# A change to a kernel

A Trainium2 kernel in raw Bass. Each change is traced through the code before it is run; then its result is given, and at the end why.

## The inputs

The reference program's inputs, by name, type and shape:

~~~text
L0_attn_x: float32 [2, 1024, 128]
L0_attn_W_attn: float32 [128, 384]
L0_attn_b_attn: float32 [384]
L0_attn_W_proj: float32 [128, 128]
L0_attn_b_proj: float32 [128]
L0_ffn_weight: float32 [128, 128]
L0_ffn_ln_gamma: float32 [128]
L0_ffn_ln_beta: float32 [128]
L1_attn_Wq: float32 [1024, 128]
L1_attn_Wk: float32 [256, 128]
L1_attn_Wv: float32 [256, 128]
L1_attn_Wo: float32 [128, 1024]
L1_ffn_W_lin: float32 [128, 128]
L1_ffn_b_lin: float32 [128]
L1_ffn_gate_w: float32 [8, 128]
L1_ffn_left: float32 [8, 128, 4]
L1_ffn_right: float32 [8, 4, 128]
~~~

## The kernel

This version passes the check below. Parts that the changes do not touch are left out, as marked.

~~~python
from contextlib import ExitStack
import concourse.bass as bass
from concourse import mybir
F32 = mybir.dt.float32
BF16 = mybir.dt.bfloat16
ALU = mybir.AluOpType
ACT = mybir.ActivationFunctionType
AX = mybir.AxisListType
P = 128
B, T, C = 2, 1024, 128
NT = B * T // P
TPB = T // P
SPAN = 512
NSPAN = B * T // SPAN
TPS = SPAN // P
# ... lines 16 to 20 left out
ALIBI_ROWS = 4
PRODUCTS = [(0, 0), (0, 1), (0, 2), (1, 0), (1, 1), (2, 0)]
MAX_K = ALIBI_ROWS + len(PRODUCTS) * D0
EXP_K = MAX_K + 3
HALF = P // 2
PAIRS = GH // 2
STRIP = 32
H1, KV1, D1 = 16, 4, 64
HPG = H1 // KV1
# ... lines 30 to 37 stand in the diff
WCOLS = {}
_at = 0
for _name, _n in [("ident", P), ("attn", 3 * C), ("bq", 1), ("bk", 1), ("bv", 1), ("lng", 1), ("lnb", 1),
                  ("bproj", 1), ("ffn0", C), ("proj", C), ("q1", H1 * D1),
                  ("k1", KV1 * D1), ("v1", KV1 * D1), ("wo1", QT * C), ("lin1", C),
                  ("gl1", GL), ("blin", 1)]:
    WCOLS[_name] = (_at, _at + _n)
    _at += _n
NW = _at
# ... lines 47 to 53 stand in the diff
NC_ = _at
UNITS = [(0, [(0, 0, 512)]), (0, [(1, 1, 384), (3, 3, 128)]), (0, [(2, 2, 256)]),
         (1, [(0, 4, 512)]), (1, [(1, 4, 512)]), (1, [(2, 4, 512)]), (1, [(3, 4, 512)]),
         (1, [(4, 4, 512)]), (1, [(5, 5, 384), (7, 7, 128)]), (1, [(6, 6, 256)])]
# ... lines 58 to 60 left out
ORDER = [(0, 1, 3, 2), (6, 7, 5, 4)]
# ... lines 62 to 66 left out
ROW = [6, 8]
ROWS_AT = [0, 6 * TPS]
PLACE = {0: (3, 6), 1: (11, 1), 2: (22, 1), 3: (27, 9), 4: (32, 1), 5: (37, 1), 6: (41, 1), 7: (48, 1), 8: (28, 1)}
# ... lines 70 to 125 left out
def build(nc, x, w, wright, consts, alibi_q, alibi_k, masks, chosen, out):
    alibi_q, alibi_k, masks, chosen = (v.bitcast(BF16) for v in (alibi_q, alibi_k, masks, chosen))
    with ExitStack() as ctx:
        def sb(name, shape, dt=F32, c=ctx):
            return c.enter_context(nc.sbuf_tensor(name, shape, dt))
        def sem(name):
            return ctx.enter_context(nc.semaphore(name))
        PS = ctx.enter_context(nc.psum_tensor("PS", [P, 8, 512], F32))
# ... lines 134 to 137 left out
        W = {n: w_sb[:, a:b] for n, (a, b) in WCOLS.items()}
        K = {n: c_sb[:, a:b] for n, (a, b) in CCOLS.items()}
        xn = sb("xn", [P, NT, C])
        xnT = sb("xnT", [P, B * T])
# ... lines 142 to 177 left out
        l1 = ExitStack()
        faded = xn[:, 0:QT // 2, :].rearrange("p (k o) (q e) -> p (k o q) e", k=QT // 2, q=2)
        twT = xn[0:E1 * R1, TPB:NT, :].rearrange("p (s n) c -> p s (n c)", s=2)
        oT = sb("oT", [P, 2, QT, SPAN], F32, l1)
        fT = sb("fT", [P, SPAN], F32, l1)
        vdec = sb("vdec", [P, 2, KV1, HPG, D1], F32, l1)
        vk = sb("vk", [P, 2, 2 * KV1 * D1], F32, l1)
        sm = sb("sm", [P, 4, SPAN], F32, l1)
        by_sin = sb("by_sin", [P, SIN_SLOTS, SPAN], F32, l1)
        turned = sb("turned", [P, TURN_SLOTS, SPAN], F32, l1)
        qr = sb("qr", [P, 2, QT, SPAN], F32, l1)
# ... lines 189 to 195 stand in the diff
            taken[0] += n * c
            return spare[:, taken[0] - n * c:taken[0]].rearrange("p (n c) -> p n c", n=n)
        gl_sb, ex = of_spare(TPS, GL), of_spare(TPS, E1)
        sc = of_spare(TPS, 2 * E1)
        kept, top, col = of_spare(TPS, 2 * E1), of_spare(TPS, 8), of_spare(3, TPS)
        shift1 = of_spare(1, TPB)[:, 0, :]
        tw = w_sb[:, WCOLS["attn"][0]:WCOLS["attn"][0] + NT * E1 * R1].rearrange("p (n c) -> p n c", n=NT)
        q_scr = nc.dram_tensor("q_scr", [B, H0, MAX_K, T], BF16, kind="Internal").ap()
# ... lines 204 to 239 left out
        s_glx = sem("s_glx"); s_ex = sem("s_ex"); s_tw = sem("s_tw"); s_shift = sem("s_shift")
        s_zero = sem("s_zero")
        s_pj, s_pj_free = sem("s_pj"), sem("s_pj_free")
# ... lines 243 to 249 stand in the diff
        s_state, s_faded = sem("s_state"), sem("s_faded")
        s_o, s_oT = sem("s_o"), sem("s_oT")
        RA, RD = [], []
        FIRST = range(NSPAN // B)
        SECOND = range(NSPAN // B, NSPAN)
        UB = [("v", i) for i in FIRST] + [("bias", 0)] + [("xnT", i) for i in SECOND]
        UB += [(name, i) for i in SECOND for name in "qk"] + [("v", i) for i in SECOND]
        UB_EARLY = ITEM_AT_TURN - UB_FROM
        UB_AT = {n: k for k, n in enumerate(UB)}
# ... lines 259 to 280 left out
        GATE_CHUNK = 1
        Z = [("vk", 0)]
        for c in range(NCH):
            i, ch = divmod(c, TPS)
# ... lines 285 to 290 left out
            if ch == 1:
                PJ.append(("gl", i))
            if c == GATE_CHUNK:
                Z += [("xn1T", j) for j in SECOND]
            if c + 1 < NCH:
                Z.append(("vk", c + 1))
        Z += [("twT", NSPAN - 1), ("out", NSPAN - 1)]
# ... lines 298 to 311 stand in the diff
            i, m = divmod(n, PROJ)
            engine.wait_ge(s_kr, 2 * i + min(m, 2))
            if QT * i + max(m - 2, 0):
                engine.wait_ge(s_qr, QT * i + max(m - 2, 0))
        A_at = {n: i for i, n in enumerate(RA)}
        D_at = {n: i for i, n in enumerate(RD)}
# ... lines 318 to 321 left out
        def _(sp):
# ... lines 323 to 332 left out
            for b in range(B):
                sp.dma_start(q_scr[b, :, 0:ALIBI_ROWS, :], alibi_q).then_inc(s_scr_fixed, 16)
                for r0, r1, k0 in ((0, ALIBI_ROWS, 0), (MAX_K, EXP_K, ALIBI_ROWS)):
                    rows = alibi_k[k0:k0 + r1 - r0].rearrange("(o r) t -> o r t", o=1)
                    sp.dma_start(k_scr[b, :, r0:r1, :], rows.broadcast_to([H0, r1 - r0, T])).then_inc(s_scr_fixed, 16)
            def store_parts(b):
                for a in range(3):
                    for n in range(2):
                        sp.wait_ge(s_part[a], NSPAN * b + n + 3)
                        for j, product in enumerate(PRODUCTS):
                            if product[n] == a:
                                at = ALIBI_ROWS + D0 * j
                                sp.dma_start((q_scr, k_scr)[n][b, :, at:at + D0, :], parts[b][:, n, a, :]).then_inc(s_scr[b], 16)
            def load_ops(n):
# ... lines 347 to 354 left out
                for odd in range(2):
                    for op, scr, rows in ((q_op, q_scr, MAX_K), (k_op, k_scr, EXP_K)):
                        src = scr[b, GH * g + odd:GH * g + GH:2, :, :].rearrange("h r t -> r h t")
                        sp.dma_start(op[rows_of(odd, rows), slot, :, :], src).then_inc(s_op[slot], 16)
            def load_m(n, half):
# ... lines 360 to 362 left out
                for h in range(GH):
                    at = rows_of(h, 0).start + MAX_K
# ... lines 365 to 398 left out
            for c in range(NCH):
                i, ch = divmod(c, TPS)
# ... lines 401 to 406 left out
        def _(pe):
            mm, tr = nc.tensor.matmul, nc.tensor.transpose
# ... lines 409 to 436 left out
            def item(k):
# ... lines 438 to 451 left out
                elif kind == "max":
# ... lines 453 to 460 left out
                    for t, (i, j, nb, at) in enumerate(ROUNDS[r]):
                        for odd in range(2):
                            rows = rows_of(odd, MAX_K)
                            last = mm(PS[:, ring + odd, P * at:P * (at + nb)], q_op[rows, slot, pair, P * i:P * i + P],
                                      k_op[rows, slot, pair, P * j:P * (j + nb)], start=(t == 0), stop=(r not in DIAGONALS),
                                      skip_group_check=True)
# ... lines 467 to 510 left out
                else:
                    pe.wait_ge(s_mpart, 2 * n + u + 1)
                    o = PS[0:3 * GH, ring, :].bitcast(BF16)
                    for i in range(TPS):
                        at = ORDER[u][i] - TPS * u
                        last = tr(o[:, P * at:P * at + P], mpart[:, TPS * u + i, :, :].rearrange("p h a -> p (h a)"), ident_b)
                    last.then_inc(s_item, 1)
            def scores(s, heads):
# ... lines 519 to 526 left out
                at = 0
                for j, i0, nn in UNITS[u][1]:
                    for h in heads:
                        rows = rows_of(h, EXP_K)
# ... lines 531 to 535 left out
            def pv(s):
# ... lines 537 to 543 left out
                at = 0
# ... lines 545 to 552 left out
            def unit_b(k, part):
# ... lines 554 to 556 left out
                ps = PS[:, k % 3, :]
                tiles = range(TPS // 2 * part, TPS // 2 * (part + 1))
# ... lines 559 to 610 left out
            def turn_heads(i, g):
                b, half = divmod(i, 2)
                ps = unit_d(("yt", i, g))
# ... lines 614 to 617 left out
            def outputs_turned(i):
                ps = unit_a(("yT", i))
# ... lines 620 to 623 left out
            def project(i):
                ps = unit_a(("proj", i))
                mm(ps, wq_c[:, :], xn2T[:, SPAN * i:SPAN * i + SPAN], start=True, stop=False)
                pe.wait_ge(freeA, A_at[("yT", i)] + 1)
                mm(ps, W["proj"], yT[:, i % 2, :], start=False, stop=True).then_inc(fillA, 1)
            def back(i):
                pe.wait_ge(freeA, A_at[("proj", i)] + 1)
                ps = unit_d(("back", i))
# ... lines 632 to 639 left out
            def bank7(name):
                k = Z_at[name]
                if k:
                    pe.wait_ge(s_zf, k)
                return PS[:, 7, :]
            def project1(i, ms):
                if i == NSPAN:
                    return
                for m in ms:
                    w = W["k1"][:, P * m:P * m + P] if m < 2 else W["q1"][:, P * (m - 2):P * (m - 2) + P]
                    mm(bank01(("p", i, m)), w, xnT[:, SPAN * i:SPAN * i + SPAN], start=True, stop=True).then_inc(s_pj, 1)
            def chunk_vk(c):
                if c == NCH:
                    return
                i, ch = divmod(c, TPS)
                ps = bank7(("vk", c))
                mm(ps[:, 0:KV1 * D1], xnT[:, P * c:P * c + P], W["v1"], start=True, stop=True)
                pe.wait_ge(s_kr, 2 * (i + 1))
# ... lines 658 to 718 stand in the diff
                cs = slice(SPAN * i, SPAN * i + SPAN)
                mm(ps, W["lin1"], xnT[:, cs], start=True, stop=False)
                pe.wait_ge(s_zf, Z_at[("twT", i)] + 1)
                mm(ps, right_sb[:, :], twT[:, i % 2, :], start=False, stop=False)
                pe.wait_ge(s_oT, 2 * TPS * (i + 1))
                for kt in range(QT):
                    last = mm(ps, W["wo1"][:, C * kt:C * kt + C], oT[:, i % 2, kt, :], start=False, stop=(kt == QT - 1))
                last.then_inc(s_z, 1)
            def span_back(i):
                ps = bank01(("back", i))
                pe.wait_ge(s_zf, Z_at[("out", i)] + 1)
                for j in range(TPS):
                    last = tr(ps[:, P * j:P * j + P], fT[:, P * j:P * j + P], W["ident"])
                last.then_inc(s_pj, 1)
            def turn_late(i):
                ps = bank7(("xn1T", i))
# ... lines 735 to 738 left out
            def gate(i):
                ps = bank01(("gl", i))
                if i in SECOND:
                    pe.wait_ge(s_zf, Z_at[("xn1T", i)] + 1)
# ... lines 743 to 746 left out
            def turn_weighted(i):
                ps = bank7(("twT", i))
# ... lines 749 to 761 left out
            pe.wait_ge(freeD, len(RD))
            pe.wait_ge(s_zero, 1)
            chunk_vk(0)
# ... lines 765 to 771 stand in the diff
                    span_out(i - 1)
# ... lines 773 to 792 stand in the diff
        @block.vector
        def _(v):
            n_dve = [0]
# ... lines 796 to 805 left out
            def moments(b, eps, load=False):
                tiles = range(TPB * b, TPB * b + TPB)
# ... lines 808 to 817 left out
            def normalise(b, turn):
                v.wait_ge(s_std, turn + 1)
                t = slice(TPB * b, TPB * b + TPB)
                link(vec.reciprocal(rstd[:, t], rstd[:, t]))
                for i in range(TPB * b, TPB * b + TPB):
                    vec.tensor_scalar(xn[:, i, :], x_sb[:, i, :], mv[:, i, 0:1], rstd[:, i:i + 1],
                                      ALU.subtract, ALU.mult).then_inc(s_xn, 1)
# ... lines 825 to 837 left out
            vec.tensor_scalar(W["attn"][:, 0:C], W["attn"][:, 0:C], float(D0) ** -0.5, None, ALU.mult).then_inc(s_wq, 1)
            vec.tensor_scalar(small[:, 7:8], W["bq"], float(D0) ** -0.5, None, ALU.mult).then_inc(s_wq, 1)
# ... lines 840 to 882 left out
            def item(k):
# ... lines 884 to 889 left out
                if kind == "max":
                    pair, r = MAX_OF[u]
                    of_pair = slice(2 * pair, 2 * pair + 2)
                    at, step = PLACE[r]
# ... lines 894 to 921 left out
            def maxima(n, half, k):
# ... lines 923 to 927 left out
                rows = pmax[:, :, ROWS_AT[half]:ROWS_AT[half] + ROW[half] * TPS]
# ... lines 929 to 931 left out
            def normalise_heads(i, g, ps):
                ps = ps.rearrange("p (m w) -> p m w", w=STRIP)
# ... lines 934 to 994 left out
            def gate_products(i):
# ... lines 996 to 1000 left out
                vec.tensor_tensor(tw[:, TPS * i:TPS * i + TPS, :].rearrange("p n (e r) -> p n e r", r=R1),
                                  gl_sb[:, :, E1:].rearrange("p n (e r) -> p n e r", r=R1),
                                  kept[:, :, 0:E1].rearrange("p n (e o) -> p n e o", o=1).broadcast_to([P, TPS, E1, R1]),
                                  ALU.mult).then_inc(s_tw, 1)
                v.wait_ge(s_tw, i + 1)
            def scales_of_norm():
# ... lines 1007 to 1009 left out
                vec.scalar_tensor_tensor(out=shift1, in0=mv[:, t, 0], scalar=-1.0, in1=rstd[:, t],
                                         op0=ALU.mult, op1=ALU.mult).then_inc(s_shift, 1)
            def rope(i, ms):
                if i == NSPAN:
                    return
                for m in ms:
                    n = PROJ * i + m
                    k = PJ_at[("p", i, m)]
                    v.wait_ge(s_pj, k + 1)
# ... lines 1019 to 1025 stand in the diff
                    if n >= SIN_SLOTS:
                        q, slot = divmod(n - SIN_SLOTS, TURN_SLOTS)
# ... lines 1028 to 1058 stand in the diff
            def span_back(i):
                k = PJ_at[("back", i)]
                v.wait_ge(s_pj, k + 1)
                xs = x_sb[:, TPS * i:TPS * i + TPS, :]
                vec.tensor_tensor(xs, PS[:, k % 2, :].rearrange("p (n c) -> p n c", n=TPS), xs, ALU.add).then_inc(s_pj_free, 1)
            after_attention()
            v.wait_ge(s_zero, 1)
            for c in range(NCH):
                i, ch = divmod(c, TPS)
                f = PROJ_OF[ch]
# ... lines 1069 to 1085 stand in the diff
                if ch == 1:
                    gate_logits(i)
                if ch == 2:
                    gate_weights(i)
                if ch == 3:
# ... lines 1091 to 1093 left out
        def _(a):
            sca = nc.scalar
# ... lines 1096 to 1099 left out
            def root(turn, dst=rstd, tiles=range(NT)):
                a.wait_ge(s_var, turn + 1)
                part_ = slice(tiles[0], tiles[-1] + 1)
                sca.activation(dst[:, part_], std[:, part_], ACT.Sqrt).then_inc(s_std, 1)
            bias = (small[:, 7:8], W["bk"])
            def second(m):
                a.wait_ge(s_left, m + 1)
                sca.copy(part_of(m, 1), rest[:, m % NSPAN, :]).then_inc(s_part[1], 1)
            root(0, tiles=range(TPB))
            for i in FIRST:
                a.wait_ge(s_xt_ps, i + 1)
                sca.copy(xnT[:, SPAN * i:SPAN * i + SPAN], PS[:, i, :]).then_inc(s_xt, 1)
            a.wait_ge(s_front, 16)
            a.wait_ge(s_wq, 2)
            for m in range(NSPAN):
                a.wait_ge(s_qk, m + 1)
                sca.activation(part_of(m, 0), PS[:, FRONT_BANK[m], :], ACT.Identity, bias=bias[m % 2]).then_inc(s_part[0], 1)
# ... lines 1117 to 1120 left out
            def item(k):
# ... lines 1122 to 1126 left out
                if kind == "prep":
                    pair, o = divmod(u, 2)
                    sca.copy(ops[o][:, 0, pair, :], PS[:, ring:ring + 2, :].rearrange("p a t -> p (a t)")).then_inc(s_used[k % 2], 1)
# ... lines 1130 to 1138 left out
            for k, (name, i) in enumerate(UB):
# ... lines 1140 to 1142 left out
                ps = PS[:, k % 3, :]
                if name == "xnT":
                    sca.copy(xnT[:, SPAN * i:SPAN * i + SPAN], ps).then_inc(s_unit_used, 1)
                elif name == "bias":
                    sca.activation(small[:, 8:9], ps[:, 0:1], ACT.Identity, bias=W["bproj"]).then_inc(s_unit_used, 1)
                elif name == "v":
                    a.wait_ge(s_vaug, 2)
                    sca.copy(vaug[:, TPS * i:TPS * i + TPS, :, 0:D0],
                             ps.rearrange("p (n h d) -> p n h d", n=TPS, d=D0)).then_inc(s_unit_used, 1)
                else:
                    m = 2 * i + "qk".index(name)
                    a.wait_ge(s_part[2], NSPAN)
                    sca.activation(rest[:, m - NSPAN, :], ps, ACT.Identity, bias=bias[m % 2]).then_inc(s_unit_used, 1)
                    a.wait_ge(s_unit_used, k + 1)
                    sca.copy(part_of(m, 0), rest[:, m - NSPAN, :]).then_inc(s_part[0], 1)
            def acc(s):
                n, u = divmod(s, NU)
                if u in (2, 9):
# ... lines 1161 to 1164 left out
                    sca.copy(yacc[:, n, SPAN * half:SPAN * half + SPAN], PS[:, 7, :]).then_inc(s_acc, 1)
            for s in range(NSTEP + 1):
# ... lines 1167 to 1182 left out
                if s == LN1_STEP:
                    root(B + 1, tiles=range(TPB))
            for i in SECOND:
                sca.copy(yT[:, i % 2, :], wait_a(("yT", i))).then_inc(freeA, 1)
                sca.activation(sT[:, i % 2, :], wait_a(("proj", i)), ACT.Identity, bias=small[:, 8:9]).then_inc(freeA, 1)
            a.wait_ge(s_big, 48)
            def chunk_vk(c):
                if c == NCH:
                    return
# ... lines 1192 to 1211 stand in the diff
                if i:
                    a.wait_ge(s_pj, PJ_at[("back", i - 1)] + 1)
                sca.activation(fT[:, :], PS[:, 7, :], ACT.Identity, bias=W["blin"]).then_inc(s_zf, 1)
            def bank7_to(name, dst, rows=P):
                a.wait_ge(s_z, Z_at[name] + 1)
                sca.copy(dst, PS[0:rows, 7, :]).then_inc(s_zf, 1)
            def weighted(i):
# ... lines 1219 to 1234 stand in the diff
                    sca.copy(oT[:, i % 2, HPG * pr:HPG * pr + HPG, P * ch:P * ch + P],
                             PS[:, 4 + pr, :].rearrange("p (k t) -> p k t", k=HPG)).then_inc(s_oT, 1)
                if c == GATE_CHUNK - 1:
                    root(B + 2, tiles=range(TPB, NT))
# ... lines 1239 to 1246 stand in the diff
                        sca.activation(xn[:, j, :], x_sb[:, j, :], ACT.Identity, bias=shift1[:, j - TPB:j - TPB + 1],
                                       scale=rstd[:, j:j + 1]).then_inc(s_xn, 1)
            weighted(NSPAN - 1)
            span_out(NSPAN - 1)
        @block.gpsimd
        def _(g_):
            po = nc.gpsimd
            po.memset(vaug[:, :, :, :], 0.0).then_inc(s_vaug, 1)
            g_.wait_ge(s_vaug, 1)
            po.memset(vaug[:, :, :, D0:D0 + 1], 1.0).then_inc(s_vaug, 1)
            po.memset(pmax[:, :, :], -3.0e38).then_inc(s_pads, 1)
            po.memset(ones[:, :], 1.0).then_inc(s_pads, 1)
            def left(m):
                g_.wait_ge(s_part[0], m + 1)
                po.tensor_tensor(rest[:, m - NSPAN, :], rest[:, m - NSPAN, :], part_of(m, 0), ALU.subtract).then_inc(s_left, 1)
            def third(m):
                g_.wait_ge(s_part[1], m + 1)
                g_.wait_ge(s_left, m + 1)
                po.tensor_tensor(part_of(m, 2), rest[:, m - NSPAN, :], part_of(m, 1), ALU.subtract).then_inc(s_part[2], 1)
            n_split = [0]
            def split_maxima(n, half):
                def link(ins):
                    n_split[0] += 1
                    ins.then_inc(s_split, 1)
                    g_.wait_ge(s_split, n_split[0])
                tiles = slice(TPS * half, TPS * half + TPS)
                mp = mpart[:, tiles, :, :].rearrange("p i h a -> p h i a")
                whole, left0, left1 = rmax[:, :, tiles], rleft[:, 0, :, tiles], rleft[:, 1, :, tiles]
                g_.wait_ge(s_rmax, 2 * n + half + 1)
# ... lines 1276 to 1281 left out
                po.tensor_copy(mp[:, :, :, 2], left1).then_inc(s_mpart, 1)
# ... lines 1283 to 1286 left out
            def normalise_again(j):
                if j == 0:
                    g_.wait_ge(s_rstd2, 1)
                    g_.wait_ge(s_unit, UB_AT["xnT", SECOND[-1]] + 1)
                po.tensor_scalar(xn[:, j, :], xn[:, j, :], rstd2[:, j:j + 1], None, ALU.mult).then_inc(s_xn2, 1)
            for s in range(NSTEP):
# ... lines 1293 to 1296 left out
                at = 0
                for j, i0, nn in UNITS[s % NU][1]:
                    if i0 == j:
                        if at == 0:
                            g_.wait_ge(s_exp, GH * (s + 1))
                        blk = prob[:, s % P_SLOTS, :, at:at + P]
                        po.affine_select(out=blk, in_=blk, compare_op=ALU.is_ge, fill=0.0, base=0,
                                         pattern=[[0, GH], [1, P]], channel_multiplier=-1).then_inc(s_tri, 1)
                    at += nn
                split_at(s)
                if X2_STEP <= s < X2_STEP + NT:
                    normalise_again(s - X2_STEP)
                if 0 < s <= NSPAN:
# ... lines 1310 to 1316 stand in the diff
                for m in ms:
                    n = PROJ * i + m
                    g_.wait_ge(s_turned[n % TURN_SLOTS], 32 * (n // TURN_SLOTS + 1))
# ... lines 1320 to 1350 stand in the diff
def _out_heads():
    tiles = _tile_heads()
    tiles[HPG:] = tiles[HPG:, ::-1]
    return tiles.reshape(-1)
def _layer_1_constants():
    import numpy as np
    inv = 1.0 / 10000.0 ** (np.arange(0, D1, 2, dtype=np.float64) / D1)
    angle = np.outer(inv, np.arange(T, dtype=np.float64))
    cos = np.tile(np.repeat(np.cos(angle), 2, axis=0), (2, 1))
    sin = np.sin(angle)
# ... lines 1361 to 1372 stand in the diff
    import numpy as np
    bf = lambda v: (v.astype(np.float32).view(np.uint32) >> 16).astype(np.uint16)
    t = np.arange(T)
    coarse, fine = t // 4 * 4, t % 4
    one = np.ones(T)
    k_rows = np.stack([coarse, fine, one, one, one, one, one])
    q_rows = np.stack([[s * one, s * one, -s * coarse, -s * fine] for s in 0.5 ** np.arange(1, H0 + 1)])
    row = np.arange(P)
    masks = np.stack([np.eye(P), np.where(row[None, :] > row[:, None], -1e30, 0.0)], axis=1)
    chosen = np.zeros((P, 2, PAIRS, 4, P))
    for h in range(GH):
        pair, at = h // 2, HALF * (h % 2)
# ... lines 1385 to 1396 left out
    return bf(q_rows), bf(k_rows), bf(masks), bf(np.concatenate([chosen.reshape(P, -1), fixed], axis=1))
def kernel(**inputs):
    import numpy as np
    import concourse.bacc as bacc
    from concourse.bass_utils import run_bass_kernel_spmd
    a = {k: np.asarray(v) for k, v in inputs.items()}
    wq, wk, wv, wo = (a["L1_attn_" + n] for n in ("Wq", "Wk", "Wv", "Wo"))
    def paired(wt, heads):
        return wt.reshape(heads, 2, D1 // 2, C).transpose(0, 2, 1, 3).reshape(heads * D1, C)
    heads = _tile_heads().reshape(-1)
    by_tile = lambda wt: wt.reshape(H1, D1, -1)[heads].reshape(H1 * D1, -1)
    col = lambda v: v.reshape(C, 1)
    parts = {
        "ident": np.eye(P, dtype=np.float32), "attn": a["L0_attn_W_attn"], "proj": a["L0_attn_W_proj"], "ffn0": a["L0_ffn_weight"],
        "q1": by_tile(paired(wq, H1)).T, "k1": paired(wk, KV1).T, "v1": wv.T,
        "wo1": wo.T.reshape(H1, D1, C)[_out_heads()].reshape(QT, P, C).transpose(1, 0, 2).reshape(P, QT * C),
        "lin1": a["L1_ffn_W_lin"].T,
        "gl1": np.concatenate([a["L1_ffn_gate_w"].T, a["L1_ffn_left"].transpose(1, 0, 2).reshape(C, E1 * R1)], axis=1),
        "bq": col(a["L0_attn_b_attn"][:C]), "bk": col(a["L0_attn_b_attn"][C:2 * C]),
        "bproj": col(a["L0_attn_b_proj"]), "lng": col(a["L0_ffn_ln_gamma"]), "lnb": col(a["L0_ffn_ln_beta"]),
        "blin": col(a["L1_ffn_b_lin"]), "bv": col(a["L0_attn_b_attn"][2 * C:]),
    }
    q_rows, k_rows, masks, chosen = _layer_0_constants()
    arrays = {
        "x_dram": np.ascontiguousarray(a["L0_attn_x"].reshape(B * T, C)),
        "w_dram": np.ascontiguousarray(np.concatenate([parts[n] for n in WCOLS], axis=1)),
        "right_dram": np.ascontiguousarray(a["L1_ffn_right"].reshape(E1 * R1, C)),
# ... lines 1424 to 1431 left out
~~~

## The check

Each version is built for the chip and then run in the instruction-level simulator with its race detector on. The run must end, and the outputs must be finite and agree with the reference within bounds. A version can fail by a data race, a semaphore race, a deadlock, NaN or inf, wrong values, a read of memory that it has not written, or a refusal by the build. The simulator fills memory that was never written with NaN and refuses most reads of bytes that still belong to an earlier tile.

## Change 1, to the kernel above

~~~diff
--- before.py
+++ after.py
@@ -30,8 +30,9 @@
 QT = H1 * D1 // P
 NCH = B * T // P
 PROJ = 2 + QT
+SUB, SPB = P // 2, 2 * TPB
+STATES = 3
 PROJ_OF = [range(0, 4), range(4, 8), range(8, PROJ), range(0)]
-V_BY_ACT = 0
 SIN_SLOTS, TURN_SLOTS = 3, 4
 E1, R1, TOPK = 8, 4, 2
 GL = E1 + E1 * R1
@@ -47,7 +48,7 @@
 FRONT, MID = WCOLS["bv"][0], WCOLS["q1"][0]
 CCOLS = {}
 _at = 0
-for _name, _n in [("cos", T), ("sin", T), ("decay", H1 * P), ("qdec", QT * P), ("kdec", H1),
+for _name, _n in [("cos", T), ("sin", T), ("decay", H1 * D1), ("qdec", QT * P), ("kdec", H1),
                   ("blkdec", QT)]:
     CCOLS[_name] = (_at, _at + _n)
     _at += _n
@@ -189,7 +190,7 @@
         kr = sb("kr", [P, 2, 2, SPAN], F32, l1)
         apart = sb("apart", [P, 6 * T], F32, l1)
         qd = sb("qd", [P, 2, QT, P], F32, l1)
-        state = sb("state", [P, 2, QT, D1], F32, l1)
+        state = sb("state", [P, STATES, QT, D1], F32, l1)
         l1.close()
         spare, taken = apart[:, :], [0]
         def of_spare(n, c):
@@ -243,7 +244,7 @@
         s_turned = [sem(f"s_turned{i}") for i in range(TURN_SLOTS)]
         s_qr = sem("s_qr"); s_kr = sem("s_kr");
         s_z, s_zf = sem("s_z"), sem("s_zf")
-        s_vd, s_vd_a = sem("s_vd"), sem("s_vd_a")
+        s_vd = sem("s_vd")
         s_qd = sem("s_qd")
         s_sc, s_sm = sem("s_sc"), sem("s_sm")
         s_kv = sem("s_kv")
@@ -298,14 +299,12 @@
         PJ.append(("back", NSPAN - 1))
         PJ_at = {n: k for k, n in enumerate(PJ)}
         Z_at = {n: k for k, n in enumerate(Z)}
-        def sums(c):
-            return c - c // TPB
-        def later(c):
-            return c - (c + TPB - 1) // TPB
-        def fades(c):
-            return c - (c + TPB - 1) // TPB - c // TPB
-        def states(c):
-            return sums(c)
+        def states(u):
+            return u - u // SPB
+        def fades(u):
+            return u - u // SPB - (u + 1) // SPB
+        def half_of(s):
+            return slice(SUB * s, SUB * s + SUB)
         def bank_a(k):
             return 2 + k % 2, 2
         def wait_rotated(engine, n):
@@ -658,61 +657,65 @@
                 for pr in range(2):
                     last = tr(ps[:, KV1 * D1 + P * pr:KV1 * D1 + P * pr + P], kr[:, i % 2, pr, P * ch:P * ch + P], W["ident"])
                 last.then_inc(s_z, 1)
-            def score_pair(c, pr):
-                m = KV1 * c + 2 * pr
-                if m >= 2:
-                    pe.wait_ge(s_sm, m)
+            def scores1(c):
+                if c:
+                    pe.wait_ge(s_sm, 2 * c)
+                    pe.wait_ge(s_state, states(2 * c))
                 i, ch = divmod(c, TPS)
-                t = slice(P * ch, P * ch + P)
-                if ch == 0:
-                    pe.wait_ge(s_kr, 2 * (i + 1))
-                    pe.wait_ge(s_qr, QT * i + HPG * (pr + 1))
-                tiles = slice(HPG * pr, HPG * pr + HPG)
-                for q in range(2):
-                    rows = slice(D1 * q, D1 * q + D1)
-                    mm(PS[:, 2 + q, :].rearrange("p (a t) -> p a t", a=HPG), kr[rows, i % 2, pr, t],
-                       qr[rows, i % 2, tiles, t], start=True, stop=True).then_inc(s_sc, 1)
+                for pr in range(2):
+                    if ch == 0:
+                        pe.wait_ge(s_kr, 2 * (i + 1))
+                        pe.wait_ge(s_qr, QT * i + HPG * (pr + 1))
+                    for s in range(2):
+                        t = slice(P * ch + SUB * s, P * ch + SUB * s + SUB)
+                        for q in range(2):
+                            rows = slice(D1 * q, D1 * q + D1)
+                            last = mm(PS[half_of(s), 2 + q, 256 * pr:256 * pr + 256].rearrange("p (a t) -> p a t", a=HPG),
+                                      kr[rows, i % 2, pr, t], qr[rows, i % 2, HPG * pr:HPG * pr + HPG, t],
+                                      start=True, stop=True, skip_group_check=True)
+                            if pr and s:
+                                last.then_inc(s_sc, 1)
             def out_rows(pr, q):
                 at = D1 * (q if pr == 0 else 1 - q)
                 return slice(at, at + D1)
-            def mix(c, pr):
+            def mix(c):
                 if c:
-                    pe.wait_ge(s_oT, 2 * c + pr - 1)
+                    pe.wait_ge(s_oT, 2 * c)
                 pe.wait_ge(s_zf, Z_at[("vk", c)] + 1)
-                for q in range(2):
-                    g = 2 * pr + q
-                    m = KV1 * c + g
-                    pe.wait_ge(s_sm, m + 1)
-                    last = mm(PS[out_rows(pr, q), 4 + pr, :], vk[:, c % 2, D1 * g:D1 * g + D1], sm[:, m % 4, :],
-                              start=True, stop=(c % TPB == 0), skip_group_check=True)
-                if c % TPB == 0:
-                    last.then_inc(s_o, 1)
-            def carry(c):
-                if c % TPB == 0:
+                pe.wait_ge(s_sm, 2 * (c + 1))
+                for turn in range(2):
+                    for pr in range(2):
+                        s = pr ^ turn
+                        for q in range(2):
+                            g = 2 * pr + q
+                            mm(PS[out_rows(pr, q), 4 + pr, :].rearrange("p (a s t) -> p a s t", a=HPG, s=2)[:, :, s, :],
+                               vk[half_of(s), c % 2, D1 * g:D1 * g + D1],
+                               sm[half_of(s), 2 * (c % 2) + q, 256 * pr:256 * pr + 256].rearrange("p (a t) -> p a t", a=HPG),
+                               start=True, stop=(s == 0 and c % TPB == 0), skip_group_check=True)
+            def carry(c, s):
+                u = 2 * c + s
+                if u % SPB == 0:
                     return
-                pe.wait_ge(s_qd, later(c + 1))
-                pe.wait_ge(s_state, states(c))
+                pe.wait_ge(s_qd, c + 1)
+                pe.wait_ge(s_state, states(u))
                 for a in range(HPG):
                     for pr in range(2):
                         for q in range(2):
                             rows = slice(D1 * q, D1 * q + D1)
-                            last = mm(PS[out_rows(pr, q), 4 + pr, P * a:P * a + P], state[rows, c % 2, HPG * pr + a, :],
-                                      qd[rows, c % 2, HPG * pr + a, :], start=False, stop=True, skip_group_check=True)
-                        if a == HPG - 1:
+                            last = mm(PS[out_rows(pr, q), 4 + pr, P * a + SUB * s:P * a + SUB * s + SUB],
+                                      state[rows, u % STATES, HPG * pr + a, :],
+                                      qd[rows, c % 2, HPG * pr + a, half_of(s)], start=False, stop=True, skip_group_check=True)
+                        if s and a == HPG - 1:
                             last.then_inc(s_o, 1)
             def kv_sums(c):
-                if c % TPB == TPB - 1:
-                    return
-                pe.wait_ge(s_vd, (KV1 - V_BY_ACT) * (sums(c) + 1))
-                pe.wait_ge(s_vd_a, HPG * V_BY_ACT * (sums(c) + 1))
-                if c:
-                    pe.wait_ge(s_state, states(c))
+                pe.wait_ge(s_vd, KV1 * (c + 1))
                 for g in range(KV1):
                     pr, q = divmod(g, 2)
-                    last = mm(PS[D1 * q:D1 * q + D1, 6, 256 * pr:256 * pr + 256],
-                              vk[:, c % 2, KV1 * D1 + D1 * g:KV1 * D1 + D1 * g + D1],
-                              vdec[:, c % 2, g, :, :].rearrange("p h e -> p (h e)"), start=True, stop=True,
-                              skip_group_check=True)
+                    for s in range(1 if c % TPB == TPB - 1 else 2):
+                        last = mm(PS[D1 * q:D1 * q + D1, (6, 3)[s], 256 * pr:256 * pr + 256],
+                                  vk[half_of(s), c % 2, KV1 * D1 + D1 * g:KV1 * D1 + D1 * g + D1],
+                                  vdec[half_of(s), c % 2, g, :, :].rearrange("p h e -> p (h e)"), start=True, stop=True,
+                                  skip_group_check=True)
                 last.then_inc(s_kv, 1)
             def span_out(i):
                 ps = bank7(("out", i))
@@ -765,7 +768,7 @@
             for c in range(NCH):
                 i, ch = divmod(c, TPS)
                 f = PROJ_OF[ch]
-                score_pair(c, 0)
+                scores1(c)
                 if ch == 0 and i:
                     turn_weighted(i - 1)
                 if ch == 0 and i:
@@ -773,20 +776,19 @@
                 if c == GATE_CHUNK:
                     turn_late(SECOND[0])
                 project1(i + 1, f[0:1])
-                score_pair(c, 1)
-                mix(c, 0)
+                mix(c)
                 if c == GATE_CHUNK:
                     turn_late(SECOND[1])
+                carry(c, 0)
                 project1(i + 1, f[1:3])
-                mix(c, 1)
-                carry(c)
                 kv_sums(c)
+                chunk_vk(c + 1)
                 project1(i + 1, f[3:])
                 if ch == 1 and i:
                     span_back(i - 1)
                 if ch == 1:
                     gate(i)
-                chunk_vk(c + 1)
+                carry(c, 1)
             turn_weighted(NSPAN - 1)
             span_out(NSPAN - 1)
             span_back(NSPAN - 1)
@@ -1019,7 +1021,7 @@
                     if i >= 2 and m == 0:
                         v.wait_ge(s_o, 2 * TPS * (i - 1))
                         v.wait_ge(s_z, Z_at[("vk", TPS * (i - 1) - 1)] + 1)
-                        v.wait_ge(s_sc, KV1 * TPS * (i - 1))
+                        v.wait_ge(s_sc, 2 * TPS * (i - 1))
                     t = slice(SPAN * (i % 2), SPAN * (i % 2) + SPAN)
                     dst = kr[:, i % 2, m, :] if m < 2 else qr[:, i % 2, m - 2, :]
                     note(vec.tensor_tensor(dst, PS[:, k % 2, :], K["cos"][:, t], ALU.mult))
@@ -1028,31 +1030,31 @@
                         v.wait_ge(s_turned[slot], 32 * (q + 1))
                     vec.tensor_tensor(by_sin[:, n % SIN_SLOTS, :], PS[:, k % 2, :], K["sin"][:, t],
                                       ALU.mult).then_inc(s_pj_free, 1)
-            def masked(c, g):
-                m = KV1 * c + g
-                v.wait_ge(s_sc, m + 1)
-                if m >= 4:
-                    v.wait_ge(s_o, (m - 4) // 2 + 1)
-                vec.tensor_tensor(sm[:, m % 4, :], PS[:, 2 + m % 2, :], K["decay"][:, SPAN * g:SPAN * g + SPAN], ALU.mult).then_inc(s_sm, 1)
+            def masked(c, q):
+                v.wait_ge(s_sc, 2 * c + q + 1)
+                if c >= 2:
+                    v.wait_ge(s_o, 2 * (c - 1))
+                vec.tensor_tensor(sm[:, 2 * (c % 2) + q, :], PS[:, 2 + q, :], K["decay"][:, SPAN * q:SPAN * q + SPAN],
+                                  ALU.mult).then_inc(s_sm, 1)
             def fade_q(c):
-                if c % TPB == 0:
-                    return
                 i, ch = divmod(c, TPS)
                 v.wait_ge(s_qr, QT * (i + 1))
                 if c >= 2:
                     v.wait_ge(s_o, 2 * (c - 1))
                 vec.tensor_tensor(qd[:, c % 2, :, :], qr[:, i % 2, :, P * ch:P * ch + P],
                                  K["qdec"].rearrange("p (k t) -> p k t", k=QT), ALU.mult).then_inc(s_qd, 1)
-            def advance(c):
-                if c % TPB == TPB - 1:
+            def advance(c, s):
+                u = 2 * c + s
+                if u % SPB == SPB - 1:
                     return
-                v.wait_ge(s_kv, sums(c + 1))
-                v.wait_ge(s_o, 2 * (c + 1))
-                if c % TPB:
-                    v.wait_ge(s_faded, fades(c + 1))
-                new = PS[:, 6, :].rearrange("p (k e) -> p k e", e=D1)
-                dst = state[:, (c + 1) % 2, :, :]
-                if c % TPB == 0:
+                v.wait_ge(s_kv, c + 1)
+                if c:
+                    v.wait_ge(s_o, 2 * c)
+                if u % SPB:
+                    v.wait_ge(s_faded, fades(u))
+                new = PS[:, (6, 3)[s], :].rearrange("p (k e) -> p k e", e=D1)
+                dst = state[:, (u + 1) % STATES, :, :]
+                if u % SPB == 0:
                     vec.tensor_copy(dst, new).then_inc(s_state, 1)
                 else:
                     vec.tensor_tensor(dst, new, faded, ALU.add).then_inc(s_state, 1)
@@ -1069,17 +1071,16 @@
                 masked(c, 0)
                 masked(c, 1)
                 rope(i + 1, f[0:1])
-                masked(c, 2)
-                masked(c, 3)
-                if ch < TPS - 1 and c + 1 < NCH:
+                if ch == 0:
+                    fade_q(c)
+                rope(i + 1, f[1:3])
+                if ch < TPS - 1:
                     fade_q(c + 1)
-                rope(i + 1, f[1:3])
-                advance(c)
+                advance(c, 0)
                 rope(i + 1, f[3:])
-                if ch == TPS - 1 and c + 1 < NCH:
-                    fade_q(c + 1)
                 if ch == 1 and i:
                     span_back(i - 1)
+                advance(c, 1)
                 if c == GATE_CHUNK - 1:
                     moments(1, 1e-5)
                     scales_of_norm()
@@ -1192,20 +1193,10 @@
                 k = Z_at[("vk", c)]
                 a.wait_ge(s_z, k + 1)
                 if c >= 2:
-                    a.wait_ge(s_vd, (KV1 - V_BY_ACT) * sums(c - 1))
-                    a.wait_ge(s_kv, sums(c - 1))
+                    a.wait_ge(s_vd, KV1 * (c - 1))
+                    a.wait_ge(s_kv, c - 1)
                     a.wait_ge(s_o, 2 * (c - 1))
                 sca.copy(vk[:, c % 2, :], PS[:, 7, :]).then_inc(s_zf, 1)
-            def fade_v(c):
-                if c % TPB == TPB - 1 or c == NCH:
-                    return
-                a.wait_ge(s_zf, Z_at[("vk", c)] + 1)
-                if c >= 2:
-                    a.wait_ge(s_kv, sums(c - 1))
-                for h in range(HPG * V_BY_ACT):
-                    g = h // HPG
-                    sca.mul(vdec[:, c % 2, g, h % HPG, :], vk[:, c % 2, D1 * g:D1 * g + D1],
-                            K["kdec"][:, h:h + 1]).then_inc(s_vd_a, 1)
             def span_out(i):
                 k = Z_at[("out", i)]
                 a.wait_ge(s_z, k + 1)
@@ -1219,16 +1210,16 @@
                 bank7_to(("twT", i), twT[:, i % 2, :], rows=E1 * R1)
             a.wait_ge(s_zero, 1)
             chunk_vk(0)
-            fade_v(0)
             for c in range(NCH):
                 i, ch = divmod(c, TPS)
                 if ch == 0 and i:
                     weighted(i - 1)
                     span_out(i - 1)
+                if c == GATE_CHUNK:
+                    for j in SECOND:
+                        bank7_to(("xn1T", j), xnT[:, SPAN * j:SPAN * j + SPAN])
+                chunk_vk(c + 1)
                 for pr in range(2):
-                    if c == GATE_CHUNK:
-                        j = SECOND[pr]
-                        bank7_to(("xn1T", j), xnT[:, SPAN * j:SPAN * j + SPAN])
                     a.wait_ge(s_o, 2 * c + pr + 1)
                     if i >= 2 and ch == 0 and pr == 0:
                         a.wait_ge(s_z, Z_at[("out", i - 2)] + 1)
@@ -1239,8 +1230,6 @@
                 if ch == 1:
                     a.wait_ge(s_glx, i + 1)
                     sca.activation(ex[:, :, :], ex[:, :, :], ACT.Exp).then_inc(s_ex, 1)
-                chunk_vk(c + 1)
-                fade_v(c + 1)
                 if c == GATE_CHUNK - 1:
                     a.wait_ge(s_shift, 1)
                     for j in range(TPB, NT):
@@ -1310,7 +1299,7 @@
                     third(NSPAN + s - 1)
             g_.wait_ge(s_acc, 1 + 2 * len(GROUPS))
             g_.wait_ge(s_big, 48)
-            po.memset(state[:, :, :, :], 0.0).then_inc(s_zero, 1)
+            po.memset(state[:, 0, 0, :], 0.0).then_inc(s_zero, 1)
             def rotate(i, ms):
                 if i == NSPAN:
                     return
@@ -1320,31 +1309,30 @@
                     dst, done = (kr[:, i % 2, m, :], s_kr) if m < 2 else (qr[:, i % 2, m - 2, :], s_qr)
                     po.tensor_tensor(dst, dst, turned[:, n % TURN_SLOTS, :], ALU.add).then_inc(done, 1)
             def fade_v(c):
-                if c % TPB == TPB - 1:
-                    return
                 kdec = K["kdec"].rearrange("p (g h o) -> p g h o", g=KV1, o=1)
                 g_.wait_ge(s_zf, Z_at[("vk", c)] + 1)
                 if c >= 2:
-                    g_.wait_ge(s_kv, sums(c - 1))
-                for g in range(V_BY_ACT, KV1):
+                    g_.wait_ge(s_kv, c - 1)
+                for g in range(KV1):
                     po.tensor_tensor(vdec[:, c % 2, g, :, :],
                                      vk[:, c % 2, D1 * g:D1 * g + D1].rearrange("p (o e) -> p o e", o=1).broadcast_to([P, HPG, D1]),
                                      kdec[:, g, :, :].broadcast_to([P, HPG, D1]), ALU.mult).then_inc(s_vd, 1)
-            def fade_state(c):
-                if c % TPB in (0, TPB - 1):
+            def fade_state(u):
+                if u % SPB in (0, SPB - 1):
                     return
-                g_.wait_ge(s_state, states(c))
+                g_.wait_ge(s_state, states(u))
                 fade = K["blkdec"].rearrange("p (k o) -> p k o", o=1).broadcast_to([P, QT, D1])
-                po.tensor_tensor(faded, state[:, c % 2, :, :], fade, ALU.mult).then_inc(s_faded, 1)
+                po.tensor_tensor(faded, state[:, u % STATES, :, :], fade, ALU.mult).then_inc(s_faded, 1)
             rotate(0, range(PROJ))
             fade_v(0)
             for c in range(NCH):
                 i, ch = divmod(c, TPS)
                 if ch:
                     rotate(i + 1, PROJ_OF[ch - 1])
+                fade_state(2 * c + 1)
                 if c + 1 < NCH:
                     fade_v(c + 1)
-                    fade_state(c + 1)
+                    fade_state(2 * c + 2)
 def _tile_heads():
     import numpy as np
     return np.arange(H1).reshape(KV1 // 2, 2, HPG).transpose(0, 2, 1).reshape(QT, 2)
@@ -1361,12 +1349,14 @@
     sin = np.tile(np.stack([sin, -sin], axis=1).reshape(D1, T), (2, 1))
     slope = (2.0 ** (-8.0 / H1 * np.arange(1, H1 + 1))).astype(np.float32).astype(np.float64)
     t = np.arange(P, dtype=np.float64)
-    late = t[None, :] - t[:, None]
-    decay = np.concatenate([np.where(late >= 0, np.exp(-slope[h] * np.maximum(late, 0)), 0.0) for h in range(H1)], axis=1)
+    at = t % SUB
+    late = t[None, 0:SUB] - at[:, None]
+    in_banks = [HPG * (2 * pr + q) + a for q in range(2) for pr in range(2) for a in range(HPG)]
+    decay = np.concatenate([np.where(late >= 0, np.exp(-slope[h] * np.maximum(late, 0)), 0.0) for h in in_banks], axis=1)
     tiles = _tile_heads()
-    qdec = np.concatenate([np.repeat(np.exp(-slope[tiles[k]][:, None] * (t + 1.0)), D1, axis=0) for k in range(QT)], axis=1)
-    kdec = np.exp(-slope[None, :] * (P - 1.0 - t)[:, None])
-    blkdec = np.repeat(np.exp(-slope * P)[tiles].T, D1, axis=0)
+    qdec = np.concatenate([np.repeat(np.exp(-slope[tiles[k]][:, None] * (at + 1.0)), D1, axis=0) for k in range(QT)], axis=1)
+    kdec = np.exp(-slope[None, :] * (SUB - 1.0 - at)[:, None])
+    blkdec = np.repeat(np.exp(-slope * SUB)[tiles].T, D1, axis=0)
     parts = {"cos": cos, "sin": sin, "decay": decay, "qdec": qdec, "kdec": kdec, "blkdec": blkdec, }
     return np.concatenate([parts[n].astype(np.float32) for n in CCOLS], axis=1)
 def _layer_0_constants():
~~~

### Trace

**Step 1. The hunks, in order.**
- Constants: `SUB` = 64, `SPB` = 16, `STATES` = 3; `V_BY_ACT` goes.
- `decay` table: 2048 to 1024 columns. `state`: 2 to 3 slots. `s_vd_a` goes.
- `states(u)` and `fades(u)` now count half-chunks; `half_of` is new.
- PE: `scores1` (banks 2, 3), `mix` (4, 5), `carry(c, s)` (4, 5), `kv_sums` (6, and now 3), and their order.
- DVE: `masked`, `fade_q`, `advance(c, s)`, and their order.
- ACT: `fade_v` goes, `chunk_vk(c + 1)` moves ahead of the oT copies.
- GpSimd: smaller zeroing memset, `fade_v`, `fade_state(u)`.
- Host tables: decay, qdec, kdec, blkdec per 64 rows.

**Step 2. Space and tables.** `state` grows by 512 floats (2 KiB a partition) and `decay` shrinks by 1024 floats (4 KiB). `in_banks` lists q, then pr, then a: 16 heads of 64 columns, so slice `SPAN * q` holds 8 heads, in the layout of bank `2 + q`: 256 columns per `pr`, 64 per `a`. It matches.

**Step 3. Counters.** `advance` skips u = 15 and 31. states(16) = 15 and states(17) = 16, which are the advances made before each. `fade_state` skips u = 0, 15, 16, 31: fades(14) = 14, fades(16) = 14, fades(30) = 28, equal to the increments made (1..14, 17..30). `s_o` rises only under `if s and a == HPG - 1`, once per pr, and `carry(c, 1)` never has u % 16 == 0, so it is 2 per chunk. `s_sc` and `s_sm` are 2 per chunk, `s_kv` 1, `s_vd` 4. All waits use those rates.

**Step 4. Bank 3 has two users now. Can kv overwrite scores that are unread, or the reverse?** `mix(c)` waits `s_sm, 2 * (c + 1)`, so both `masked` reads are done before `kv_sums(c)` on the same PE queue. The next scores wait `pe.wait_ge(s_state, states(2 * c))`; for c = 1 that is 2, both advances of chunk 0. For c = 8 it is 15, every advance of the first batch. For c = 7 and 15 only s = 0 is summed, and advance of u = 15 or 31 returns. Bank 6 is covered by the same wait. Closed.

**Step 5. State slots.** `advance(c, 0)` writes slot (2c+1) % 3, last holding state 2c-2, read by `carry(c - 1, 0)`; `v.wait_ge(s_o, 2 * c)` covers it. `advance(c, 1)` overwrites state 2c-1, read by `carry(c - 1, 1)`, under the same wait. GpSimd's reads are covered by the `s_faded` chain. Slot 0 is the only one memset, but no carry runs at u = 0 or 16, and every other state is written by an advance before it is read. `faded` is rewritten only after `s_state` shows that its reader ended.

**Step 6. Is there a cycle in the new order?** PE `carry(c, 1)` needs `advance(c, 0)`, which needs `kv_sums(c)` (earlier on PE) and fades(2c), done by GpSimd at the end of trip c-1. At c = 1, fades(2) needs `advance(0, 1)`, which needs fades(1), which needs `advance(0, 0)`; each is earlier. `kv_sums(1)` needs `fade_v(1)`, which GpSimd makes in trip 0 after vk(1) is copied. ACT's `chunk_vk(2)` waits `s_o` 2, `s_kv` 1 and `s_vd` 4, all chunk 0, and PE's matmul for it precedes `carry(1, 1)`. At c = 4, `fade_q(4)` follows only `rope(2, f[0:1])`, whose project precedes `mix` on PE, so `carry(4, 0)` gets `s_qd` 5. At c = 15 no advance of u = 31 is awaited. No cycle shows in the printed lines; parts of the DMA queue are left out.

**Step 7. Ring reuse.** `vk` slot c+1 waits for `s_o`, `s_kv`, `s_vd` of chunk c-1. `vdec` waits `s_kv, c - 1`. `sm` and `qd` wait `s_o, 2 * (c - 1)`. The oT copies of banks 4 and 5 precede `mix(c+1)` by `pe.wait_ge(s_oT, 2 * c)`. Ordered.

**Step 8. Operands.** Contractions over `half_of(s)` take both operands at partition 0 or 64, and outputs start at 0 or 64 too. Legal. In `mix` two row tiles write bank 4 on the same quadrants, with the pr1 matmuls between them. The Trainium skill's PSUM page warns that different row tiles may not hit one bank × quadrant at once; this is possible exposure on a chip, not a certain fault here.

**Step 9. The written bits in `mix`.** The old `mix` wrote all 512 columns of a bank's 64 rows with one `start=True`. Now each half of the columns has its own, `start=True, stop=(s == 0 and c % TPB == 0)`. Question: does the second start harm the first half before `carry` adds to it?

The run for pr = 0, bank 4, rows `out_rows(0, q)`: turn 0 gives s = 0, turn 1 gives s = 1. For pr = 1, bank 5: turn 0 gives s = 1, turn 1 gives s = 0. The PSUM page states that a first matmul clears the bits of the whole 2 KiB bank on the quadrants it writes, and that a later matmul without the flag overwrites where the bit is clear. Both halves use the same 64 rows, so the same two quadrants. After `mix`, bank 4 has bits set only on the s = 1 columns, and bank 5 only on the s = 0 columns.

`carry(c, s)` then issues `start=False` into columns `P * a + SUB * s`. At c = 0, `carry(0, 1)`: bank 4 adds properly, bank 5 finds clear bits and overwrites, so the local part of the second 64 rows is lost for the pr = 1 heads. At c = 1, `carry(1, 0)` overwrites bank 4's s = 0 columns and adds in bank 5; `carry(1, 1)` overwrites bank 5's s = 1 columns. Does a carry repair itself? Each column gets one carry matmul per row group, so no.

**Step 10. Does anything else set those bits?** Between `mix` and the carries, PE touches banks 0, 1, 3, 6 and 7 only. The passing code itself uses `start=(t == 0)` for several column blocks of one bank in the "max" item, which depends on a start clearing more than the columns it writes. `skip_group_check=True` removes the check of groups. The fault survives.

**Step 11. Size and kind.** The lost term is the attention inside a 64-row block, the least decayed part, for half of the heads in nearly every block. Data written is finite and initialised, so no NaN.

**Step 12. Weighing.** Waits, counts, slots and bank 3 hold on the printed lines. The certain fault, on every schedule, is the second `start=True` in `mix` clearing the first half's bits before `carry` accumulates. The row-tile overlap of step 8 ranks below it as only possible. The forecast is a run that ends with finite, wrong outputs.

Verdict before the run: it gives wrong values (chance of passing: 6 in 100).

### Result

The version failed with a data race.

~~~text
PsumBankConflict: PSUM bank conflict (core 0): PE WRITE(PS) and the earlier PE WRITE(PS) both use PSUM bank 4, partitions 0-31, and nothing orders them: the earlier instruction is PE instruction #1709 and engine PE is only synchronized with PE instructions through #1707. PSUM collision: two Tensor Engine matmuls from different row tiles (stationary operands at SBUF partitions 0 and 64, tiling mode 64x64) write the same PSUM bank quadrant (partitions 0-63 and 0-63) without ordering. The PE array runs different row tiles of one tiling mode concurrently; on trn2 this is NRT error 1004 (PSUM_COLLISION) at 4 or more fp32 columns per matmul and silently wrong sums at 1-2 columns.
Prior Instruction I-2948 :  PE Matmult wait:S[s_sm]>=2 out=[dt.float32@PS_set+2048:[[4096, 64], [128, 4], [1, 64]]] in=[dt.float32@sm_set:[[2048, 64], [1, 256]], dt.float32@vk_set:[[1024, 64], [1, 64]]] start_tensor_calc=True stop_tensor_calc=True tile_size=(64, 64) tile_position=(0, 0) 
Current Instruction I-2952 :  PE Matmult out=[dt.float32@PS_set+2112:[[4096, 64], [128, 4], [1, 64]]] in=[dt.float32@sm_set+131072:[[2048, 64], [1, 256]], dt.float32@vk_set+65536:[[1024, 64], [1, 64]]] start_tensor_calc=True stop_tensor_calc=False tile_size=(64, 64) tile_position=(64, 0) 
~~~

## Trying a fix

Step 8 named this overlap: I-2948 and I-2952 write bank 4, partitions 0-63, from row tiles 0 and 64, unordered. Turn 1 must wait for turn 0, and `carry` for `mix`. Step 9 holds too, so only turn 0 may start. One PE-counted semaphore supplies both waits.

~~~diff
--- before.py
+++ after.py
@@ -245,5 +245,5 @@
         s_qr = sem("s_qr"); s_kr = sem("s_kr");
         s_z, s_zf = sem("s_z"), sem("s_zf")
-        s_vd = sem("s_vd")
+        s_vd, s_mix = sem("s_vd"), sem("s_mix")
         s_qd = sem("s_qd")
         s_sc, s_sm = sem("s_sc"), sem("s_sm")
@@ -685,16 +685,20 @@
                 pe.wait_ge(s_sm, 2 * (c + 1))
                 for turn in range(2):
+                    if turn:
+                        pe.wait_ge(s_mix, 2 * c + 1)
                     for pr in range(2):
                         s = pr ^ turn
                         for q in range(2):
                             g = 2 * pr + q
-                            mm(PS[out_rows(pr, q), 4 + pr, :].rearrange("p (a s t) -> p a s t", a=HPG, s=2)[:, :, s, :],
-                               vk[half_of(s), c % 2, D1 * g:D1 * g + D1],
-                               sm[half_of(s), 2 * (c % 2) + q, 256 * pr:256 * pr + 256].rearrange("p (a t) -> p a t", a=HPG),
-                               start=True, stop=(s == 0 and c % TPB == 0), skip_group_check=True)
+                            last = mm(PS[out_rows(pr, q), 4 + pr, :].rearrange("p (a s t) -> p a s t", a=HPG, s=2)[:, :, s, :],
+                                      vk[half_of(s), c % 2, D1 * g:D1 * g + D1],
+                                      sm[half_of(s), 2 * (c % 2) + q, 256 * pr:256 * pr + 256].rearrange("p (a t) -> p a t", a=HPG),
+                                      start=(turn == 0), stop=(s == 0 and c % TPB == 0), skip_group_check=True)
+                    last.then_inc(s_mix, 1)
             def carry(c, s):
                 u = 2 * c + s
                 if u % SPB == 0:
                     return
+                pe.wait_ge(s_mix, 2 * (c + 1))
                 pe.wait_ge(s_qd, c + 1)
                 pe.wait_ge(s_state, states(u))
~~~

Each turn raises `s_mix` once, so turn 1 waits for 2c + 1 and both carries for 2c + 2, all from earlier PE instructions; no cycle arises. `scores1` and `kv_sums` keep one row tile per bank. Turn 1 without a start finds clear bits and overwrites, keeping turn 0's bits for `carry`. The new semaphore takes the place of `s_vd_a`. The left-out DMA waits and a second fault in the half-chunk order remain the main risks. Chance of passing: 84 in 100.

The patched version passed the check.

The wait before turn 1 orders the pair that the check refused. The pair of `mix` and `carry` was never reported, since the run stopped first, and no run left out the wait in `carry`; that wait rests on the same rule. The patch orders the writes themselves, and it was not run on a chip. It gives up the overlap between the two turns of `mix`, and between `mix` and `carry(c, 0)`. For `carry(c, 1)` the `s_mix` wait adds nothing, since its `s_state` wait already follows `kv_sums(c)`. No run tested `start=(turn == 0)` alone.

## Why change 1 failed

The deciding rule is in the message and on the Trainium skill's PSUM page: different row tiles may not write one bank × quadrant at once, and software must order them. Disjoint columns do not help. Before the change `mix` contracted all 128 rows, so it had no row tiles.

The page measures such writes raising `PSUM_COLLISION`, so the hazard is real on a chip. Whether this four-instruction spacing always overlaps was not run.

The trace in hindsight. Step 8 found the pair and dropped it: "with the pr1 matmuls between them", then "this is possible exposure on a chip, not a certain fault here." The check includes a race detector, and a missing order is enough for it. The printed code shows no wait between the two turns. Each matmul writes 256 columns, above the four at which the error is raised. Step 12 then ranked this below the written bits, and so wrongly forecast a run that ends with wrong values.

Step 8 also stopped at `mix`. `carry` uses row tile q on partitions that `mix` had written from the other half, and needed the same test.

The second fault, in step 9, stands by the PSUM page, but the failing run stopped before it could show.

To carry over. When a contraction is split into row tiles, such as 64-row halves, list for every PSUM bank × quadrant which stationary start partitions write it. Writes from two different ones in one tiling mode must be ordered by a semaphore wait, directly or through another engine's waits, or by an explicit drain, even with disjoint columns and other matmuls in between.
